# A change to a kernel

A Trainium2 kernel in Tile. Each change is traced through the code before it is run; then its result is given, and at the end why.

## The inputs

From the reference program:

~~~python
kernel_name = 'mk_cond_seq_d1_seqx_r2_82b53c'
~~~

The reference program's inputs, by name, type and shape:

~~~text
x: float32 [32, 128, 512]
cond_1024: float32 [32, 512]
mask_BxS_bk0: bool [32, 128]
L0_cond_ada_w: float32 [512, 1536]
L0_cond_ada_b: float32 [1536]
L0_cond_ssm_w1: float32 [512, 512]
L0_cond_ssm_b1: float32 [512]
L0_cond_ssm_w2: float32 [512, 512]
L0_cond_ssm_b2: float32 [512]
L0_cond_bwd_w1: float32 [512, 512]
L0_cond_bwd_b1: float32 [512]
L0_cond_bwd_w2: float32 [512, 512]
L0_cond_bwd_b2: float32 [512]
L0_cond_ffada_w: float32 [512, 1536]
L0_cond_ffada_b: float32 [1536]
L0_cond_ff_w1: float32 [512, 1024]
L0_cond_ff_b1: float32 [1024]
L0_cond_ff_w2: float32 [1024, 512]
L0_cond_ff_b2: float32 [512]
~~~

## The kernel

This version passes the check below.

~~~python
from contextlib import ExitStack
import concourse.bass as bass
import concourse.tile as tile
from concourse import mybir
from concourse.bass import ts
from concourse.masks import make_identity
from concourse._compat import with_exitstack
F32 = mybir.dt.float32
I32 = mybir.dt.int32
U8 = mybir.dt.uint8
BF16 = mybir.dt.bfloat16
AF = mybir.ActivationFunctionType
ALU = mybir.AluOpType
AX = mybir.AxisListType
EPS = 1e-6
FAR = 8192.0
@with_exitstack
def kernel_body(
    ctx: ExitStack,
    tc: tile.TileContext,
    x: bass.AP,
    cond: bass.AP,
    mask: bass.AP,
    ada_w: bass.AP,
    ada_b: bass.AP,
    ssm_w1: bass.AP,
    ssm_b1: bass.AP,
    ssm_w2: bass.AP,
    ssm_b2: bass.AP,
    bwd_w1: bass.AP,
    bwd_b1: bass.AP,
    bwd_w2: bass.AP,
    bwd_b2: bass.AP,
    ffada_w: bass.AP,
    ffada_b: bass.AP,
    ff_w1: bass.AP,
    ff_b1: bass.AP,
    ff_w2: bass.AP,
    ff_b2: bass.AP,
    out: bass.AP,
):
    nc = tc.nc
    B, S, D = x.shape
    P = 128
    assert S == P
    G = 4
    NG = B // G
    KC = D // P
    FF = ff_w1.shape[1]
    HC = FF // P
    NS = 512
    NH = NS // 2
    NC = NS // P
    assert 2 * D == FF and G * S == 512 and D == 512 and B == 32
    T = B * S
    x_rows = x.rearrange("b s d -> (b s) d")
    out_rows = out.rearrange("b s d -> (b s) d")
    const = ctx.enter_context(tc.tile_pool(name="const", bufs=1))
    xp = ctx.enter_context(tc.tile_pool(name="xp", bufs=2 * G + 2))
    xnp = ctx.enter_context(tc.tile_pool(name="xnp", bufs=G + 2))
    xtp = ctx.enter_context(tc.tile_pool(name="xtp", bufs=2))
    hp = ctx.enter_context(tc.tile_pool(name="hp", bufs=2 * HC))
    tp = ctx.enter_context(tc.tile_pool(name="tp", bufs=4))
    stp = ctx.enter_context(tc.tile_pool(name="stp", bufs=4))
    dram = ctx.enter_context(tc.tile_pool(name="dram", bufs=1, space=bass.MemoryType.DRAM))
    ps_t = ctx.enter_context(tc.tile_pool(name="ps_t", bufs=2, space=bass.MemoryType.PSUM))
    ps_h = ctx.enter_context(tc.tile_pool(name="ps_h", bufs=3, space=bass.MemoryType.PSUM))
    ps_o = ctx.enter_context(tc.tile_pool(name="ps_o", bufs=3, space=bass.MemoryType.PSUM))
    early = ExitStack()
    adap = early.enter_context(tc.tile_pool(name="adap", bufs=KC))
    gsp = early.enter_context(tc.tile_pool(name="gsp", bufs=2))
    mask_u8 = const.tile([B, S], U8, name="mask_u8")
    nc.scalar.dma_start(mask_u8, mask)
    t_sb = tp.tile([B, D], F32, tag="t", name="t_sb")
    nc.sync.dma_start(t_sb, cond)
    def broadcast_rows(t, vec, queue):
        n = vec.shape[0] // D
        each = t.shape[0] // n
        for j in range(n):
            queue.dma_start(
                t[j * each : (j + 1) * each, :],
                vec[ts(j, D)].rearrange("(o d) -> o d", o=1).to_broadcast([each, D]),
            )
    def load_ada(w, which):
        rows = []
        for k in range(KC):
            t = adap.tile([P, 3 * D], F32, tag="ada", name=f"ada_{which}_{k}")
            nc.sync.dma_start(t, w[ts(k, P), :])
            rows.append(t)
        return rows
    modb_a = gsp.tile([3 * B, D], F32, tag="modb", name="modb_a", bufs=1)
    broadcast_rows(modb_a, ada_b, nc.scalar)
    n_bias = 2 * KC + HC
    bias_rows = const.tile([n_bias, P], F32, name="bias_rows")
    at = 0
    col = {}
    for key, vec in (("ssm1", ssm_b1), ("bwd1", bwd_b1), ("ff1", ff_b1)):
        n = vec.shape[0] // P
        nc.scalar.dma_start(bias_rows[at : at + n, :], vec.rearrange("(c p) -> c p", p=P))
        col[key] = at
        at += n
    w1 = const.tile([P, KC, FF], F32, name="w1")
    w2 = const.tile([P, HC, D], F32, name="w2")
    fw1 = const.tile([P, KC, FF], F32, name="fw1")
    fw2 = const.tile([P, HC, D], F32, name="fw2")
    ada_a = load_ada(ada_w, "a")
    for j, w in enumerate((ssm_w1, bwd_w1)):
        nc.sync.dma_start(w1[:, :, ts(j, D)], w.rearrange("(k p) f -> p k f", p=P))
    for j, w in enumerate((ssm_w2, bwd_w2)):
        nc.sync.dma_start(w2[:, ts(j, KC), :], w.rearrange("(k p) f -> p k f", p=P))
    b2 = const.tile([P, D], F32, name="b2")
    b2b = tp.tile([P, D], F32, tag="t", name="b2b")
    fb2 = const.tile([P, D], F32, name="fb2")
    modb_f = gsp.tile([3 * B, D], F32, tag="modb", name="modb_f", bufs=1)
    for t, vec in ((b2, ssm_b2), (b2b, bwd_b2), (modb_f, ffada_b), (fb2, ff_b2)):
        broadcast_rows(t, vec, nc.sync)
    def statistics(src, name):
        n = len(src)
        mv = stp.tile([P, n, 2], F32, tag=f"mv{n}", name=f"mv_{name}")
        for i in range(n):
            st = stp.tile([P, 6], F32, tag="st", name=f"st_{name}_{i}")
            nc.vector.bn_stats(st, src[i])
            nc.vector.bn_aggr(mv[:, i, :], st)
        ve = stp.tile([P, n], F32, tag=f"ve{n}", name=f"ve_{name}")
        nc.vector.tensor_scalar(ve, mv[:, :, 1], EPS, None, ALU.add)
        rstd = stp.tile([P, n], F32, tag=f"rstd{n}", name=f"rstd_{name}")
        nc.gpsimd.tensor_tensor(rstd, ve, half[:, :n], ALU.pow)
        return mv, rstd
    def normalise(src, name):
        mv, rstd = statistics(src, name)
        tiles = []
        for i in range(len(src)):
            t = xnp.tile([P, D], F32, tag="xn", name=f"xn_{name}_{i}")
            nc.vector.tensor_scalar(
                t, src[i], mv[:, i, 0:1], rstd[:, i : i + 1], ALU.subtract, ALU.mult
            )
            tiles.append(t)
        return tiles
    def modulated_slots(src, picked, c, mod, name):
        scale = of_slots(picked, c, mod, 1, ps_o, "o", f"sc_{name}")
        shift = of_slots(picked, c, mod, 0, ps_h, "h", f"sh_{name}")
        mv, rstd = statistics([src], name)
        t = xnp.tile([P, D], F32, tag="xn", name=f"xn_{name}")
        nc.vector.scalar_tensor_tensor(t, src, mv[:, 0, 0:1], scale, ALU.subtract, ALU.mult)
        nc.vector.scalar_tensor_tensor(t, t, rstd, shift, ALU.mult, ALU.add)
        return t
    def transposed_slots(xn, dst, name):
        ptr = ps_t.tile([P, 512], F32, tag="tr", name=f"ptr_{name}")
        for k in range(KC):
            nc.tensor.transpose(ptr[:, ts(k, P)], xn[:, ts(k, P)], ident)
        nc.scalar.copy(dst, ptr.rearrange("p (k s) -> p k s", s=P))
    def hidden(xT, n, w, bcol, func, name):
        h = []
        for f in range(HC):
            ph = ps_h.tile([P, 512], F32, tag="h", name=f"ph_{name}_{f}")
            for k in range(KC):
                nc.tensor.matmul(
                    ph[:, :n], w[:, k, ts(f, P)], xT[:, k, :], start=(k == 0), stop=(k == KC - 1)
                )
            t = hp.tile([P, G * S], F32, tag="h", name=f"h_{name}_{f}")
            nc.scalar.activation(
                t[:, :n], ph[:, :n], func, bias=biasT[:, bcol + f : bcol + f + 1]
            )
            h.append(t)
        return h
    def project(i, h, w, bias, gate, name):
        po = ps_o.tile([P, 512], F32, tag="o", name=f"po_{name}_{i}")
        for f in range(HC):
            nc.tensor.matmul(po, h[f][:, ts(i, P)], w[:, f, :], start=(f == 0), stop=(f == HC - 1))
        t = tp.tile([P, D], F32, tag="t", name=f"t_{name}_{i}")
        nc.vector.tensor_tensor(t, po, bias, ALU.add)
        nc.vector.tensor_tensor(t, t, gate, ALU.mult)
        return t
    def pick_slots(h):
        part = ts(h, NH)
        nc.vector.tensor_scalar(inside[:, part], slot_row[:, part], behind, None, ALU.is_lt)
        nc.vector.scalar_tensor_tensor(
            pick[:, part], slot_row[:, part], first, inside[:, part], ALU.is_ge, ALU.mult
        )
    def tokens_of(picked, slots, n, name):
        pl = ps_t.tile([P, 512], F32, tag="tr", name=f"pl_{name}")
        for c in range(n):
            nc.tensor.matmul(pl[:, ts(c, S)], picked[:B, ts(c, P)], rank, start=True, stop=True)
        view = pl[:, : n * S].rearrange("p (c s) -> p c s", s=S)
        before = stp.tile([P, n, S - 1], F32, tag=f"before{n}", name=f"before_{name}", bufs=1)
        nc.vector.tensor_tensor(
            before,
            view[:, :, : S - 1],
            slots.unsqueeze(2).to_broadcast([P, n, S - 1]),
            ALU.is_le,
        )
        token = stp.tile([P, n], F32, tag=f"token{n}", name=f"token_{name}", bufs=1)
        nc.vector.tensor_reduce(token, before, axis=AX.X, op=ALU.add)
        token_i = const.tile([P, n], I32, name=f"token_i_{name}")
        nc.vector.tensor_tensor(token_i, token, view[:, :, S - 1], ALU.add)
        return token_i
    def gather(dst, token_col):
        nc.gpsimd.indirect_dma_start(
            out=dst,
            out_offset=None,
            in_=x_rows,
            in_offset=bass.IndirectOffsetOnAxis(ap=token_col, axis=0),
        )
    xc = []
    def find_slots(h):
        part = slice(h * NC // 2, (h + 1) * NC // 2)
        return tokens_of(pick[:, ts(h, NH)], slot_col[:, part], NC // 2, f"s{h}")
    def gather_slots(token_i):
        for c in range(NC // 2):
            t = xp.tile([P, D], F32, tag="x", name=f"xc_{len(xc)}")
            gather(t, token_i[:, c : c + 1])
            xc.append(t)
    def modulation(rows, modb, which):
        nc.vector.tensor_scalar(modb[B : 2 * B], modb[B : 2 * B], 1.0, None, ALU.add)
        pm = ps_o.tile([P, 512], F32, tag="o", name=f"pm_{which}")
        for k in range(KC):
            for j in range(3):
                nc.tensor.matmul(
                    pm[ts(j, B), :],
                    sT[:, k, :],
                    rows[k][:, ts(j, D)],
                    start=(k == 0),
                    stop=(k == KC - 1),
                )
        mod = const.tile([3 * B, D], F32, name=f"mod_{which}")
        nc.vector.tensor_tensor(mod, pm[: 3 * B, :], modb, ALU.add)
        return mod
    def of_slots(picked, c, mod, j, pool, tag, name):
        t = pool.tile([P, 512], F32, tag=tag, name=name)
        nc.tensor.matmul(
            t, picked[ts(j, B), ts(c, P)], mod[ts(j, B), :], start=True, stop=True
        )
        return t
    gates = {}
    def prepared(h):
        xT = xtp.tile([P, KC, NS], F32, tag="xT", name=f"xT_s{h}")[:, :, :NH]
        for c in range(NC // 2):
            at = h * (NC // 2) + c
            t = modulated_slots(xc[at], pick, at, mod1, f"s{at}")
            gate = of_slots(pick, at, mod1, 2, ps_o, "o", f"gate_s{at}")
            transposed_slots(t, xT[:, :, ts(c, P)], f"s{at}")
            gates[at] = gsp.tile([P, D], F32, tag="gs", name=f"gs_{at}")
            nc.scalar.copy(gates[at], gate)
        return xT
    def finish_slots(h, h1):
        for c in range(NC // 2):
            at = h * (NC // 2) + c
            t = project(c, h1, w2, b2, gates[at], f"s{at}")
            nc.vector.tensor_tensor(t, t, xc[at], ALU.add)
            nc.sync.dma_start(x1_rows[ts(at, P), :], t)
    biasT = const.tile([P, n_bias], F32, name="biasT")
    x1_rows = dram.tile([NS, D], F32, name="x1_rows")
    opening = ExitStack()
    opening.enter_context(
        tc.manual_schedule(
            engines={
                mybir.EngineType.PE,
                mybir.EngineType.DVE,
                mybir.EngineType.Activation,
                mybir.EngineType.Pool,
            }
        )
    )
    ident = const.tile([P, P], F32, name="ident")
    make_identity(nc, ident)
    upper = const.tile([B, 2, 4, B], BF16, name="upper")
    nc.vector.memset(upper, 1.0)
    for j, op in enumerate((ALU.is_gt, ALU.is_ge)):
        nc.gpsimd.affine_select(
            out=upper[:, j],
            in_=upper[:, j],
            compare_op=op,
            fill=0.0,
            base=0,
            pattern=[[0, 4], [1, B]],
            channel_multiplier=-1,
        )
    lower = const.tile([P, P], BF16, name="lower")
    nc.vector.memset(lower, 1.0)
    nc.gpsimd.affine_select(
        out=lower,
        in_=lower,
        compare_op=ALU.is_ge,
        fill=0.0,
        base=0,
        pattern=[[1, P]],
        channel_multiplier=-1,
    )
    slot_row = const.tile([P, NS], F32, name="slot_row")
    nc.gpsimd.iota(
        slot_row,
        pattern=[[1, NS]],
        base=0,
        channel_multiplier=0,
        allow_small_or_imprecise_dtypes=True,
    )
    slot_col = const.tile([P, NC], F32, name="slot_col")
    nc.gpsimd.iota(
        slot_col,
        pattern=[[P, NC]],
        base=0,
        channel_multiplier=1,
        allow_small_or_imprecise_dtypes=True,
    )
    rank = const.tile([B, S], F32, name="rank")
    nc.gpsimd.iota(
        rank[:, S - 1 : S],
        pattern=[[0, 1]],
        base=0,
        channel_multiplier=S,
        allow_small_or_imprecise_dtypes=True,
    )
    half = const.tile([P, G], F32, name="half")
    nc.vector.memset(half, -0.5)
    mask_f = const.tile([B, S], F32, name="mask_f")
    nc.vector.tensor_copy(mask_f, mask_u8)
    count = const.tile([B, 1], BF16, name="count")
    with nc.allow_low_precision(reason="whole numbers up to 128"):
        nc.vector.tensor_reduce(count, mask_f, axis=AX.X, op=ALU.add)
    pb = ps_t.tile([P, 512], F32, tag="tr", name="pb")
    nc.tensor.transpose(pb[:, :B], mask_f, ident[:B, :B])
    for j in range(2):
        nc.tensor.matmul(
            pb[:, B + j : B + j + 1],
            upper[:, j].rearrange("p c b -> p (c b)"),
            count,
            start=True,
            stop=True,
        )
    edges = const.tile([P, 2], F32, name="edges")
    nc.vector.tensor_copy(edges, pb[:, B : B + 2])
    first, behind = (edges[:, j : j + 1] for j in range(2))
    maskT = const.tile([P, B], BF16, name="maskT")
    nc.vector.tensor_copy(maskT, pb[:, :B])
    pg = ps_t.tile([P, 512], F32, tag="tr", name="pg")
    nc.tensor.matmul(pg[:B, :S], maskT, lower, start=True, stop=True)
    inside = tp.tile([P, NS], F32, tag="t", name="inside")
    pick = const.tile([P, NS], F32, name="pick")
    pick_slots(0)
    nc.vector.tensor_scalar(rank[:, : S - 1], pg[:B, : S - 1], first[:B], None, ALU.add)
    token_i = find_slots(0)
    s_sb = tp.tile([B, D], F32, tag="t", name="s_sb")
    nc.scalar.activation(s_sb, t_sb, AF.Silu)
    warm = stp.tile([1, 1], F32, tag="warm", name="warm", bufs=1)
    nc.scalar.activation(warm, s_sb[0:1, 0:1], AF.Gelu)
    sT = const.tile([P, KC, B], F32, name="sT")
    ptr = ps_t.tile([P, 512], F32, tag="tr", name="ptr_s")
    for k in range(KC):
        nc.tensor.transpose(ptr[:, ts(k, B)], s_sb[:, ts(k, P)], ident[:B, :B])
    nc.scalar.copy(sT.rearrange("p k b -> p (k b)"), ptr[:, : KC * B])
    gather_slots(token_i)
    pick_slots(1)
    every = const.tile([B, 2, P], BF16, name="every")
    nc.vector.memset(every, 1.0)
    nc.gpsimd.affine_select(
        out=every[:, 1],
        in_=every[:, 1],
        compare_op=ALU.is_gt,
        fill=0.0,
        base=2 * G,
        pattern=[[0, P]],
        channel_multiplier=-1,
    )
    mod1 = modulation(ada_a, modb_a, "a")
    xT_s = prepared(0)
    token_i = find_slots(1)
    gather_slots(token_i)
    ptr = ps_t.tile([P, 512], F32, tag="tr", name="ptr_b")
    nc.tensor.transpose(ptr[:, :n_bias], bias_rows, ident[:n_bias, :n_bias])
    nc.scalar.copy(biasT, ptr[:, :n_bias])
    h1 = hidden(xT_s, NH, w1, col["ssm1"], AF.Gelu, "s0")
    xT_s = prepared(1)
    nc.vector.tensor_tensor(b2, b2, b2b, ALU.add)
    finish_slots(0, h1)
    slot_of = const.tile([B, S], F32, name="slot_of")
    nc.vector.tensor_scalar(slot_of, pg[:B, :S], first[:B], -1.0 - FAR, ALU.add, ALU.add)
    nc.vector.tensor_tensor(slot_of, slot_of, mask_f, ALU.mult)
    nc.vector.tensor_scalar(slot_of, slot_of, FAR, None, ALU.add)
    pp = ps_t.tile([P, 512], F32, tag="tr", name="pp")
    nc.tensor.transpose(pp[:, :B], slot_of, ident[:B, :B])
    slot_i = const.tile([P, B], I32, name="slot_i")
    nc.vector.tensor_copy(slot_i, pp[:, :B])
    ffada_f = load_ada(ffada_w, "f")
    nc.sync.dma_start(fw1, ff_w1.rearrange("(k p) f -> p k f", p=P))
    nc.sync.dma_start(fw2, ff_w2.rearrange("(k p) f -> p k f", p=P))
    mod2 = modulation(ffada_f, modb_f, "f")
    modT = const.tile([P, KC, 3 * B], F32, name="modT")
    ptr = ps_t.tile([P, 512], F32, tag="tr", name="ptr_mod")
    for k in range(KC):
        nc.tensor.transpose(
            ptr[:, ts(k, 3 * B)], mod2[:, ts(k, P)], ident[: 3 * B, : 3 * B]
        )
    nc.vector.tensor_copy(modT.rearrange("p k c -> p (k c)"), ptr[:, : KC * 3 * B])
    gate_rows = dram.tile([B, D], F32, name="gate_rows")
    nc.gpsimd.dma_start(gate_rows, mod2[2 * B : 3 * B, :])
    pt = ps_t.tile([P, 512], F32, tag="tr", name="pt")
    for j in range(2):
        nc.tensor.matmul(pt[:, j : j + 1], every[:, j], count, start=True, stop=True)
    totals = const.tile([P, 2], F32, name="totals")
    nc.vector.tensor_copy(totals, pt[:, :2])
    total = totals[:, 0:1]
    start_at = const.tile([P, 1], F32, name="start_at")
    nc.vector.tensor_scalar(
        start_at, totals[:, 1:2], float(NH), -float(NS - NH), ALU.is_gt, ALU.mult
    )
    nc.vector.tensor_scalar(start_at, start_at, float(NS), None, ALU.add)
    more_f = const.tile([P, 1], F32, name="more_f")
    nc.vector.tensor_tensor(more_f, total, start_at, ALU.subtract)
    nc.vector.tensor_scalar(more_f, more_f, float(P - 1), 0.0, ALU.add, ALU.max)
    more_i = const.tile([P, 1], I32, name="more_i")
    nc.vector.tensor_copy(more_i, more_f)
    nc.vector.tensor_scalar(more_i, more_i, 7, None, ALU.logical_shift_right)
    row_l = const.tile([P, P], F32, name="row_l")
    nc.vector.tensor_scalar(row_l, slot_row[:, :P], start_at, None, ALU.add)
    col_l = const.tile([P, 1], F32, name="col_l")
    nc.vector.tensor_scalar(col_l, slot_col[:, 0:1], start_at, None, ALU.add)
    early.close()
    gp = ctx.enter_context(tc.tile_pool(name="gp", bufs=2))
    def load_x(g):
        tiles = []
        for i in range(G):
            b = g * G + i
            t = xp.tile([P, D], F32, tag="x", name=f"x_{g}_{i}")
            nc.sync.dma_start(t, x[b])
            tiles.append(t)
        return tiles
    def take_first_half(g, tiles):
        slots = NH if g < 2 else NS
        for i in range(G):
            b = g * G + i
            nc.gpsimd.indirect_dma_start(
                out=tiles[i],
                out_offset=None,
                in_=x1_rows[:slots, :],
                in_offset=bass.IndirectOffsetOnAxis(ap=slot_i[:, b : b + 1], axis=0),
                bounds_check=slots - 1,
                oob_is_err=False,
            )
    def transposed(g, xn):
        xT = xtp.tile([P, KC, G * S], F32, tag="xT", name=f"xT_{g}")
        for k in range(KC):
            ptr = ps_t.tile([P, 512], F32, tag="tr", name=f"ptr_{g}_{k}")
            for i in range(G):
                nc.tensor.transpose(ptr[:, ts(i, P)], xn[i][:, ts(k, P)], ident)
            for i in range(G):
                b = g * G + i
                nc.scalar.activation(
                    xT[:, k, ts(i, P)],
                    ptr[:, ts(i, P)],
                    AF.Identity,
                    bias=modT[:, k, b : b + 1],
                    scale=modT[:, k, B + b : B + b + 1],
                )
        return xT
    def gate_tiles(g):
        t = gp.tile([P, G, D], F32, tag="gate", name=f"gate_{g}")
        nc.gpsimd.dma_start(
            t, gate_rows[g * G : (g + 1) * G, :].unsqueeze(0).to_broadcast([P, G, D])
        )
        return t
    xt = load_x(0)
    take_first_half(0, xt)
    h1 = hidden(xT_s, NH, w1, col["ssm1"], AF.Gelu, "s1")
    xT = transposed(0, normalise(xt, "0"))
    finish_slots(1, h1)
    opening.close()
    for g in range(NG):
        if g + 1 < NG:
            xt_next = load_x(g + 1)
            take_first_half(g + 1, xt_next)
        gate = gate_tiles(g)
        h2 = hidden(xT, G * S, fw1, col["ff1"], AF.Gelu_apprx_tanh, f"f{g}")
        if g + 1 < NG:
            xT = transposed(g + 1, normalise(xt_next, f"{g + 1}"))
        for i in range(G):
            t = project(i, h2, fw2, fb2, gate[:, i, :], f"f{g}")
            nc.vector.tensor_tensor(xt[i], xt[i], t, ALU.add)
            nc.sync.dma_start(out[g * G + i], xt[i])
        if g + 1 < NG:
            xt = xt_next
    more = nc.values_load(
        more_i[0:1, 0:1],
        min_val=0,
        max_val=(T - NH) // P,
        skip_runtime_bounds_check_because="it is (the masked tokens - start + 127) / 128, at least 0",
    )
    with tc.For_i(0, more, 1):
        in_l = stp.tile([P, P], F32, tag="in_l", name="in_l", bufs=1)
        nc.vector.tensor_scalar(in_l, row_l, behind, None, ALU.is_lt)
        pick_l = stp.tile([P, P], F32, tag="pick_l", name="pick_l", bufs=1)
        nc.vector.scalar_tensor_tensor(pick_l, row_l, first, in_l, ALU.is_ge, ALU.mult)
        tok_i = tokens_of(pick_l, col_l, 1, "l")
        none = stp.tile([P, 1], F32, tag="none", name="none", bufs=1)
        nc.vector.tensor_scalar(none, col_l, total, FAR, ALU.is_ge, ALU.mult)
        to_i = stp.tile([P, 1], I32, tag="to_i", name="to_i", bufs=1)
        nc.vector.tensor_tensor(to_i, none, tok_i, ALU.add)
        xl = xp.tile([P, D], F32, tag="x", name="xl")
        gather(xl, tok_i)
        for half_no, (mod, wa, wb, bias, bcol, func) in enumerate(
            (
                (mod1, w1, w2, b2, col["ssm1"], AF.Gelu),
                (mod2, fw1, fw2, fb2, col["ff1"], AF.Gelu_apprx_tanh),
            )
        ):
            xn_l = modulated_slots(xl, pick_l, 0, mod, f"l{half_no}")
            xT_l = xtp.tile([P, KC, P], F32, tag="xTl", name=f"xT_l{half_no}", bufs=1)
            transposed_slots(xn_l, xT_l, f"l{half_no}")
            h_l = hidden(xT_l, P, wa, bcol, func, f"l{half_no}")
            gate_l = of_slots(pick_l, 0, mod, 2, ps_h, "h", f"gate_l{half_no}")
            t = project(0, h_l, wb, bias, gate_l, f"l{half_no}")
            nc.vector.tensor_tensor(xl, xl, t, ALU.add)
        nc.gpsimd.indirect_dma_start(
            out=out_rows,
            out_offset=bass.IndirectOffsetOnAxis(ap=to_i, axis=0),
            in_=xl,
            in_offset=None,
            bounds_check=T - 1,
            oob_is_err=False,
        )
        nc.vector.tensor_scalar(row_l, row_l, float(P), None, ALU.add)
        nc.vector.tensor_scalar(col_l, col_l, float(P), None, ALU.add)
_INS = [
    "x",
    "cond_1024",
    "mask_BxS_bk0",
    "L0_cond_ada_w",
    "L0_cond_ada_b",
    "L0_cond_ssm_w1",
    "L0_cond_ssm_b1",
    "L0_cond_ssm_w2",
    "L0_cond_ssm_b2",
    "L0_cond_bwd_w1",
    "L0_cond_bwd_b1",
    "L0_cond_bwd_w2",
    "L0_cond_bwd_b2",
    "L0_cond_ffada_w",
    "L0_cond_ffada_b",
    "L0_cond_ff_w1",
    "L0_cond_ff_b1",
    "L0_cond_ff_w2",
    "L0_cond_ff_b2",
]
_OUTS = [((32, 128, 512), "float32")]
def kernel(**inputs):
    import numpy as _np
    import concourse.bacc as _bacc
    import concourse.tile as _tile
    from concourse import mybir as _mybir
    from concourse.bass_utils import run_bass_kernel_spmd as _run
    nc = _bacc.Bacc("TRN2", target_bir_lowering=False, num_devices=1)
    arrays, args = {}, []
    for name in _INS:
        a = _np.ascontiguousarray(inputs[name])
        arrays[f"in_{name}_dram"] = a
        args.append(nc.dram_tensor(f"in_{name}_dram", a.shape, _mybir.dt.from_np(a.dtype), kind="ExternalInput").ap())
    for i, (shape, dtype) in enumerate(_OUTS):
        dt = _mybir.dt.from_np(_np.dtype(dtype))
        args.append(nc.dram_tensor(f"out_{i}_dram", shape, dt, kind="ExternalOutput").ap())
    with _tile.TileContext(nc) as tc:
        kernel_body(tc, *args)
    r = _run(nc, [arrays], core_ids=[0])
    got = tuple(r.results[0][f"out_{i}_dram"] for i in range(len(_OUTS)))
    return got[0]
~~~

## The check

Each version is built for the chip and then run in the instruction-level simulator with its race detector on. The run must end, and the outputs must be finite and agree with the reference within bounds. A version can fail by a data race, a semaphore race, a deadlock, NaN or inf, wrong values, a read of memory that it has not written, or a refusal by the build. The simulator fills memory that was never written with NaN and refuses most reads of bytes that still belong to an earlier tile. Tile gives a tile its slot at its first write; tiles of one tag take their slots in the order in which the code first writes them, while other ready work may be reordered; a deadlock over slots is found when the kernel is built.

## Change 1, to the kernel above

~~~diff
--- before.py
+++ after.py
@@ -67,7 +67,7 @@
     ps_h = ctx.enter_context(tc.tile_pool(name="ps_h", bufs=3, space=bass.MemoryType.PSUM))
     ps_o = ctx.enter_context(tc.tile_pool(name="ps_o", bufs=3, space=bass.MemoryType.PSUM))
     early = ExitStack()
-    adap = early.enter_context(tc.tile_pool(name="adap", bufs=KC))
+    adap = early.enter_context(tc.tile_pool(name="adap", bufs=1))
     gsp = early.enter_context(tc.tile_pool(name="gsp", bufs=2))
     mask_u8 = const.tile([B, S], U8, name="mask_u8")
     nc.scalar.dma_start(mask_u8, mask)
@@ -81,39 +81,37 @@
                 t[j * each : (j + 1) * each, :],
                 vec[ts(j, D)].rearrange("(o d) -> o d", o=1).to_broadcast([each, D]),
             )
-    def load_ada(w, which):
-        rows = []
+    def load_ada(w, which, split):
+        t = adap.tile([P, KC, 3 * D], F32, tag="ada", name=f"ada_{which}")
         for k in range(KC):
-            t = adap.tile([P, 3 * D], F32, tag="ada", name=f"ada_{which}_{k}")
-            nc.sync.dma_start(t, w[ts(k, P), :])
-            rows.append(t)
-        return rows
+            nc.sync.dma_start(t[:, k, :split], w[ts(k, P), :split])
+        if split < 3 * D:
+            nc.sync.dma_start(
+                t[:, :, split:], w[:, split:].rearrange("(k p) d -> p k d", p=P)
+            )
+        return t
     modb_a = gsp.tile([3 * B, D], F32, tag="modb", name="modb_a", bufs=1)
-    broadcast_rows(modb_a, ada_b, nc.scalar)
     n_bias = 2 * KC + HC
     bias_rows = const.tile([n_bias, P], F32, name="bias_rows")
-    at = 0
-    col = {}
-    for key, vec in (("ssm1", ssm_b1), ("bwd1", bwd_b1), ("ff1", ff_b1)):
-        n = vec.shape[0] // P
-        nc.scalar.dma_start(bias_rows[at : at + n, :], vec.rearrange("(c p) -> c p", p=P))
-        col[key] = at
-        at += n
+    col = {"ssm1": 0, "bwd1": KC, "ff1": 2 * KC}
     w1 = const.tile([P, KC, FF], F32, name="w1")
     w2 = const.tile([P, HC, D], F32, name="w2")
     fw1 = const.tile([P, KC, FF], F32, name="fw1")
     fw2 = const.tile([P, HC, D], F32, name="fw2")
-    ada_a = load_ada(ada_w, "a")
+    ada_a = load_ada(ada_w, "a", 2 * D)
     for j, w in enumerate((ssm_w1, bwd_w1)):
         nc.sync.dma_start(w1[:, :, ts(j, D)], w.rearrange("(k p) f -> p k f", p=P))
     for j, w in enumerate((ssm_w2, bwd_w2)):
         nc.sync.dma_start(w2[:, ts(j, KC), :], w.rearrange("(k p) f -> p k f", p=P))
+    ada_f = load_ada(ffada_w, "f", 3 * D)
     b2 = const.tile([P, D], F32, name="b2")
     b2b = tp.tile([P, D], F32, tag="t", name="b2b")
     fb2 = const.tile([P, D], F32, name="fb2")
     modb_f = gsp.tile([3 * B, D], F32, tag="modb", name="modb_f", bufs=1)
     for t, vec in ((b2, ssm_b2), (b2b, bwd_b2), (modb_f, ffada_b), (fb2, ff_b2)):
         broadcast_rows(t, vec, nc.sync)
+    nc.sync.dma_start(fw1, ff_w1.rearrange("(k p) f -> p k f", p=P))
+    nc.sync.dma_start(fw2, ff_w2.rearrange("(k p) f -> p k f", p=P))
     def statistics(src, name):
         n = len(src)
         mv = stp.tile([P, n, 2], F32, tag=f"mv{n}", name=f"mv_{name}")
@@ -136,9 +134,7 @@
             )
             tiles.append(t)
         return tiles
-    def modulated_slots(src, picked, c, mod, name):
-        scale = of_slots(picked, c, mod, 1, ps_o, "o", f"sc_{name}")
-        shift = of_slots(picked, c, mod, 0, ps_h, "h", f"sh_{name}")
+    def modulated(src, scale, shift, name):
         mv, rstd = statistics([src], name)
         t = xnp.tile([P, D], F32, tag="xn", name=f"xn_{name}")
         nc.vector.scalar_tensor_tensor(t, src, mv[:, 0, 0:1], scale, ALU.subtract, ALU.mult)
@@ -149,9 +145,9 @@
         for k in range(KC):
             nc.tensor.transpose(ptr[:, ts(k, P)], xn[:, ts(k, P)], ident)
         nc.scalar.copy(dst, ptr.rearrange("p (k s) -> p k s", s=P))
-    def hidden(xT, n, w, bcol, func, name):
+    def hidden(xT, n, w, bcol, func, name, parts=range(HC)):
         h = []
-        for f in range(HC):
+        for f in parts:
             ph = ps_h.tile([P, 512], F32, tag="h", name=f"ph_{name}_{f}")
             for k in range(KC):
                 nc.tensor.matmul(
@@ -210,44 +206,34 @@
             t = xp.tile([P, D], F32, tag="x", name=f"xc_{len(xc)}")
             gather(t, token_i[:, c : c + 1])
             xc.append(t)
-    def modulation(rows, modb, which):
-        nc.vector.tensor_scalar(modb[B : 2 * B], modb[B : 2 * B], 1.0, None, ALU.add)
-        pm = ps_o.tile([P, 512], F32, tag="o", name=f"pm_{which}")
+    def modulation(pm, mod, ada, modb, lo, hi):
         for k in range(KC):
-            for j in range(3):
+            for j in range(lo, hi):
                 nc.tensor.matmul(
                     pm[ts(j, B), :],
                     sT[:, k, :],
-                    rows[k][:, ts(j, D)],
+                    ada[:, k, ts(j, D)],
                     start=(k == 0),
                     stop=(k == KC - 1),
                 )
-        mod = const.tile([3 * B, D], F32, name=f"mod_{which}")
-        nc.vector.tensor_tensor(mod, pm[: 3 * B, :], modb, ALU.add)
-        return mod
+        rows = slice(lo * B, hi * B)
+        nc.vector.tensor_tensor(mod[rows], pm[rows], modb[rows], ALU.add)
     def of_slots(picked, c, mod, j, pool, tag, name):
         t = pool.tile([P, 512], F32, tag=tag, name=name)
         nc.tensor.matmul(
             t, picked[ts(j, B), ts(c, P)], mod[ts(j, B), :], start=True, stop=True
         )
         return t
-    gates = {}
-    def prepared(h):
-        xT = xtp.tile([P, KC, NS], F32, tag="xT", name=f"xT_s{h}")[:, :, :NH]
-        for c in range(NC // 2):
-            at = h * (NC // 2) + c
-            t = modulated_slots(xc[at], pick, at, mod1, f"s{at}")
-            gate = of_slots(pick, at, mod1, 2, ps_o, "o", f"gate_s{at}")
-            transposed_slots(t, xT[:, :, ts(c, P)], f"s{at}")
-            gates[at] = gsp.tile([P, D], F32, tag="gs", name=f"gs_{at}")
-            nc.scalar.copy(gates[at], gate)
-        return xT
-    def finish_slots(h, h1):
-        for c in range(NC // 2):
-            at = h * (NC // 2) + c
-            t = project(c, h1, w2, b2, gates[at], f"s{at}")
-            nc.vector.tensor_tensor(t, t, xc[at], ALU.add)
-            nc.sync.dma_start(x1_rows[ts(at, P), :], t)
+    def slot_part(at, j, pool, tag):
+        return of_slots(pick, at, mod1, j, pool, tag, f"part{j}_s{at}")
+    def keep_gate(at, gate):
+        t = gsp.tile([P, D], F32, tag="gs", name=f"gs_{at}")
+        nc.scalar.copy(t, gate)
+        return t
+    def finish_slots(at, h1, gate):
+        t = project(at % (NC // 2), h1, w2, b2, gate, f"s{at}")
+        nc.vector.tensor_tensor(t, t, xc[at], ALU.add)
+        nc.sync.dma_start(x1_rows[ts(at, P), :], t)
     biasT = const.tile([P, n_bias], F32, name="biasT")
     x1_rows = dram.tile([NS, D], F32, name="x1_rows")
     opening = ExitStack()
@@ -338,18 +324,39 @@
     pick = const.tile([P, NS], F32, name="pick")
     pick_slots(0)
     nc.vector.tensor_scalar(rank[:, : S - 1], pg[:B, : S - 1], first[:B], None, ALU.add)
-    token_i = find_slots(0)
     s_sb = tp.tile([B, D], F32, tag="t", name="s_sb")
     nc.scalar.activation(s_sb, t_sb, AF.Silu)
-    warm = stp.tile([1, 1], F32, tag="warm", name="warm", bufs=1)
-    nc.scalar.activation(warm, s_sb[0:1, 0:1], AF.Gelu)
     sT = const.tile([P, KC, B], F32, name="sT")
-    ptr = ps_t.tile([P, 512], F32, tag="tr", name="ptr_s")
+    ptr = ps_o.tile([P, 512], F32, tag="o", name="ptr_s")
     for k in range(KC):
         nc.tensor.transpose(ptr[:, ts(k, B)], s_sb[:, ts(k, P)], ident[:B, :B])
     nc.scalar.copy(sT.rearrange("p k b -> p (k b)"), ptr[:, : KC * B])
+    broadcast_rows(modb_a, ada_b, nc.scalar)
+    for key, vec in (("ssm1", ssm_b1), ("bwd1", bwd_b1), ("ff1", ff_b1)):
+        n = vec.shape[0] // P
+        nc.scalar.dma_start(
+            bias_rows[col[key] : col[key] + n, :], vec.rearrange("(c p) -> c p", p=P)
+        )
+    warm = stp.tile([1, 1], F32, tag="warm", name="warm", bufs=1)
+    nc.scalar.activation(warm, s_sb[0:1, 0:1], AF.Gelu)
+    token_i = find_slots(0)
     gather_slots(token_i)
     pick_slots(1)
+    slot_of = const.tile([B, S], F32, name="slot_of")
+    nc.vector.tensor_scalar(slot_of, pg[:B, :S], first[:B], -1.0 - FAR, ALU.add, ALU.add)
+    nc.vector.tensor_tensor(slot_of, slot_of, mask_f, ALU.mult)
+    nc.vector.tensor_scalar(slot_of, slot_of, FAR, None, ALU.add)
+    mod1 = const.tile([3 * B, D], F32, name="mod1")
+    nc.vector.tensor_scalar(modb_a[B : 2 * B], modb_a[B : 2 * B], 1.0, None, ALU.add)
+    pm = ps_o.tile([P, 512], F32, tag="o", name="pm_ss")
+    modulation(pm, mod1, ada_a, modb_a, 0, 2)
+    rows = [(slot_part(c, 1, ps_o, "o"), slot_part(c, 0, ps_h, "h")) for c in range(2)]
+    pm = ps_o.tile([P, 512], F32, tag="o", name="pm_g")
+    xT_s = xtp.tile([P, KC, NS], F32, tag="xT", name="xT_s0")[:, :, :NH]
+    xT_t = xtp.tile([P, KC, NS], F32, tag="xT", name="xT_s1")[:, :, :NH]
+    xn_s = [modulated(xc[0], *rows[0], "s0")]
+    xn_s.append(modulated(xc[1], *rows[1], "s1"))
+    modulation(pm, mod1, ada_a, modb_a, 2, 3)
     every = const.tile([B, 2, P], BF16, name="every")
     nc.vector.memset(every, 1.0)
     nc.gpsimd.affine_select(
@@ -361,29 +368,38 @@
         pattern=[[0, P]],
         channel_multiplier=-1,
     )
-    mod1 = modulation(ada_a, modb_a, "a")
-    xT_s = prepared(0)
+    transposed_slots(xn_s[0], xT_s[:, :, ts(0, P)], "s0")
     token_i = find_slots(1)
     gather_slots(token_i)
+    transposed_slots(xn_s[1], xT_s[:, :, ts(1, P)], "s1")
     ptr = ps_t.tile([P, 512], F32, tag="tr", name="ptr_b")
     nc.tensor.transpose(ptr[:, :n_bias], bias_rows, ident[:n_bias, :n_bias])
+    nc.tensor.transpose(ptr[:, n_bias : n_bias + B], slot_of, ident[:B, :B])
     nc.scalar.copy(biasT, ptr[:, :n_bias])
-    h1 = hidden(xT_s, NH, w1, col["ssm1"], AF.Gelu, "s0")
-    xT_s = prepared(1)
+    slot_i = const.tile([P, B], I32, name="slot_i")
+    nc.vector.tensor_copy(slot_i, ptr[:, n_bias : n_bias + B])
+    h1 = []
+    gs = []
+    xn_s = []
+    for c in range(2):
+        h1 += hidden(xT_s, NH, w1, 0, AF.Gelu, "s0", range(4 * c, 4 * c + 3))
+        rows = slot_part(2 + c, 1, ps_o, "o"), slot_part(2 + c, 0, ps_o, "o")
+        gs.append(keep_gate(c, slot_part(c, 2, ps_o, "o")))
+        xn_s.append(modulated(xc[2 + c], *rows, f"s{2 + c}"))
+        h1 += hidden(xT_s, NH, w1, 0, AF.Gelu, "s0", range(4 * c + 3, 4 * c + 4))
+        if c == 1:
+            transposed_slots(xn_s[0], xT_t[:, :, ts(0, P)], "s2")
     nc.vector.tensor_tensor(b2, b2, b2b, ALU.add)
-    finish_slots(0, h1)
-    slot_of = const.tile([B, S], F32, name="slot_of")
-    nc.vector.tensor_scalar(slot_of, pg[:B, :S], first[:B], -1.0 - FAR, ALU.add, ALU.add)
-    nc.vector.tensor_tensor(slot_of, slot_of, mask_f, ALU.mult)
-    nc.vector.tensor_scalar(slot_of, slot_of, FAR, None, ALU.add)
-    pp = ps_t.tile([P, 512], F32, tag="tr", name="pp")
-    nc.tensor.transpose(pp[:, :B], slot_of, ident[:B, :B])
-    slot_i = const.tile([P, B], I32, name="slot_i")
-    nc.vector.tensor_copy(slot_i, pp[:, :B])
-    ffada_f = load_ada(ffada_w, "f")
-    nc.sync.dma_start(fw1, ff_w1.rearrange("(k p) f -> p k f", p=P))
-    nc.sync.dma_start(fw2, ff_w2.rearrange("(k p) f -> p k f", p=P))
-    mod2 = modulation(ffada_f, modb_f, "f")
+    finish_slots(0, h1, gs[0])
+    transposed_slots(xn_s[1], xT_t[:, :, ts(1, P)], "s3")
+    mod2 = const.tile([3 * B, D], F32, name="mod2")
+    nc.vector.tensor_scalar(modb_f[B : 2 * B], modb_f[B : 2 * B], 1.0, None, ALU.add)
+    pm = ps_o.tile([P, 512], F32, tag="o", name="pm_f")
+    modulation(pm, mod2, ada_f, modb_f, 0, 3)
+    gate_rows = dram.tile([B, D], F32, name="gate_rows")
+    nc.gpsimd.dma_start(gate_rows, mod2[2 * B : 3 * B, :])
+    finish_slots(1, h1, gs[1])
+    gs = [keep_gate(c, slot_part(c, 2, ps_o, "o")) for c in (2, 3)]
     modT = const.tile([P, KC, 3 * B], F32, name="modT")
     ptr = ps_t.tile([P, 512], F32, tag="tr", name="ptr_mod")
     for k in range(KC):
@@ -391,8 +407,6 @@
             ptr[:, ts(k, 3 * B)], mod2[:, ts(k, P)], ident[: 3 * B, : 3 * B]
         )
     nc.vector.tensor_copy(modT.rearrange("p k c -> p (k c)"), ptr[:, : KC * 3 * B])
-    gate_rows = dram.tile([B, D], F32, name="gate_rows")
-    nc.gpsimd.dma_start(gate_rows, mod2[2 * B : 3 * B, :])
     pt = ps_t.tile([P, 512], F32, tag="tr", name="pt")
     for j in range(2):
         nc.tensor.matmul(pt[:, j : j + 1], every[:, j], count, start=True, stop=True)
@@ -436,9 +450,8 @@
                 bounds_check=slots - 1,
                 oob_is_err=False,
             )
-    def transposed(g, xn):
-        xT = xtp.tile([P, KC, G * S], F32, tag="xT", name=f"xT_{g}")
-        for k in range(KC):
+    def transposed(g, xn, xT, blocks):
+        for k in blocks:
             ptr = ps_t.tile([P, 512], F32, tag="tr", name=f"ptr_{g}_{k}")
             for i in range(G):
                 nc.tensor.transpose(ptr[:, ts(i, P)], xn[i][:, ts(k, P)], ident)
@@ -451,7 +464,6 @@
                     bias=modT[:, k, b : b + 1],
                     scale=modT[:, k, B + b : B + b + 1],
                 )
-        return xT
     def gate_tiles(g):
         t = gp.tile([P, G, D], F32, tag="gate", name=f"gate_{g}")
         nc.gpsimd.dma_start(
@@ -460,9 +472,13 @@
         return t
     xt = load_x(0)
     take_first_half(0, xt)
-    h1 = hidden(xT_s, NH, w1, col["ssm1"], AF.Gelu, "s1")
-    xT = transposed(0, normalise(xt, "0"))
-    finish_slots(1, h1)
+    h1 = hidden(xT_t, NH, w1, 0, AF.Gelu, "s1")
+    xn = normalise(xt, "0")
+    xT = xtp.tile([P, KC, G * S], F32, tag="xT", name="xT_0")
+    transposed(0, xn, xT, range(2))
+    finish_slots(2, h1, gs[0])
+    transposed(0, xn, xT, range(2, KC))
+    finish_slots(3, h1, gs[1])
     opening.close()
     for g in range(NG):
         if g + 1 < NG:
@@ -471,7 +487,8 @@
         gate = gate_tiles(g)
         h2 = hidden(xT, G * S, fw1, col["ff1"], AF.Gelu_apprx_tanh, f"f{g}")
         if g + 1 < NG:
-            xT = transposed(g + 1, normalise(xt_next, f"{g + 1}"))
+            xT = xtp.tile([P, KC, G * S], F32, tag="xT", name=f"xT_{g + 1}")
+            transposed(g + 1, normalise(xt_next, f"{g + 1}"), xT, range(KC))
         for i in range(G):
             t = project(i, h2, fw2, fb2, gate[:, i, :], f"f{g}")
             nc.vector.tensor_tensor(xt[i], xt[i], t, ALU.add)
@@ -502,7 +519,9 @@
                 (mod2, fw1, fw2, fb2, col["ff1"], AF.Gelu_apprx_tanh),
             )
         ):
-            xn_l = modulated_slots(xl, pick_l, 0, mod, f"l{half_no}")
+            scale = of_slots(pick_l, 0, mod, 1, ps_o, "o", f"sc_l{half_no}")
+            shift = of_slots(pick_l, 0, mod, 0, ps_h, "h", f"sh_l{half_no}")
+            xn_l = modulated(xl, scale, shift, f"l{half_no}")
             xT_l = xtp.tile([P, KC, P], F32, tag="xTl", name=f"xT_l{half_no}", bufs=1)
             transposed_slots(xn_l, xT_l, f"l{half_no}")
             h_l = hidden(xT_l, P, wa, bcol, func, f"l{half_no}")
~~~

### Trace

1. The diff, in order.
 - Pool `adap`: `bufs=KC` becomes 1.
 - `load_ada`: one tile `[P, KC, 3 * D]`, tag `ada`, column loads split.
 - `broadcast_rows(modb_a, ...)` and the `bias_rows` loads leave the top; `col` becomes constants.
 - `ada_f`, `fw1`, `fw2` loads move up on the sync queue.
 - `modulated` takes scale and shift; `hidden` takes `parts`.
 - `modulation` works on row blocks lo..hi of `pm` and `mod`.
 - `prepared` becomes `slot_part` and `keep_gate`; `finish_slots` handles one slot tile.
 - `ptr_s` moves to `ps_o`; the `modb_a` and bias loads reappear after `sT`; `warm`, `find_slots(0)` follow; `slot_of` moves up.
 - The schedule of hidden, gates and transposes is interleaved; `ptr_b` also holds the slot transpose.
 - `transposed` takes `xT` and blocks; the tail loop calls `of_slots` itself.

2. Space for `ada`. Before: 4 slots of 1536 × 4 = 6144 bytes, 24576 per partition. After: one slot of 4 × 1536 × 4 = 24576. No growth. The split loads cover columns 0..1023 per k, then 1024..1535 for all k; with `split` = 1536 the k loop alone fills `ada_f`. All bytes are written.

3. `ada` at one slot: `ada_a` is written first, `ada_f` second. `ada_f` waits until `modulation(pm, mod1, ada_a, modb_a, 2, 3)` has read `ada_a`. Could sync loads behind `ada_f` stall that? `b2b` shares tag `t` with `inside` and `s_sb`, which come after it, and `s_sb` feeds `sT`. The sync engine is not among the `manual_schedule` engines, so the ready `b2b` load can go ahead of the blocked `ada_f`. Four `t` slots hold `t_sb`, `b2b`, `inside`, `s_sb`. This place alone does not force a cycle.

4. Bias columns: `ssm_b1` and `bwd_b1` have 512 values, 4 rows each, `ff_b1` 8. `col` = 0, 4, 8 matches `KC` = 4 and the old running count; `n_bias` = 16. `bias_rows` is written before the `ptr_b` transpose. The `ptr_b` columns 16..47 take the slot transpose: 48 of 512, inside one bank, disjoint, each a transpose that accumulates nothing. Closed.

5. The tag `modb`. Both tiles use it in `gsp` with one slot: `modb_a = gsp.tile([3 * B, D], F32, tag="modb", name="modb_a", bufs=1)` and `modb_f = gsp.tile(..., tag="modb", name="modb_f", bufs=1)`. A tile takes its slot at its first write, in the order in which the code writes them. Which is first now?
 - Before: `broadcast_rows(modb_a, ada_b, nc.scalar)` stood right after the `tile()` call, ahead of the loop that writes `modb_f`. The order was `modb_a`, then `modb_f`.
 - After: the loop `for t, vec in ((b2, ssm_b2), (b2b, bwd_b2), (modb_f, ffada_b), (fb2, ff_b2))` still runs at the top and writes `modb_f`. The `modb_a` write now follows `sT`, inside the opening. The order is `modb_f`, then `modb_a`; the earlier `tile()` call gives `modb_a` nothing.

6. Release of that slot. `modb_f` is read last by `modulation(pm, mod2, ada_f, modb_f, 0, 3)`, on the vector engine, after `tensor_scalar(modb_f[B : 2 * B], ...)`. Only then may `modb_a` be written. Before these two, the vector stream holds `tensor_scalar(modb_a[B : 2 * B], ...)` and the `mod1` adds. DVE is in the `manual_schedule` set, so it keeps code order. Hence:
 - `modb_a` loads wait for the release of `modb_f`;
 - `modb_f`'s reads stand behind `modb_a`'s reads on DVE;
 - `modb_a`'s reads wait for `modb_a`'s loads.
 
 The ring is closed. Can reordering escape it? The sync load of `modb_f` needs nothing but its slot, which is empty at the start; and the order of first writes within the tag is fixed even if it is delayed. A second chain agrees: `mod2`'s matmuls need `ada_f`, which needs `ada_a` freed by PE's third-row matmuls; these follow `slot_part` matmuls that read `mod1`, which needs `modb_a`. PE, too, keeps code order.

7. Does another path let `modb_a` start, such as its queue? `nc.scalar.dma_start` sits on Activation, also in the manual set; it blocks there, and the later `warm`, biases and GELUs queue behind it. Nothing on those engines ahead of the loads touches `modb_f`. No release exists before the block.

8. Remaining places.
 - `modulation` rows 0..63 and 64..95 start at partitions 0 and 64; all three operands share the start. The +1 on `modb_a[32:64]` precedes the first add.
 - `ps_o` has 3 slots: in the opening `ptr_s`, `pm_ss`, `part1_s0`, `part1_s1`, `pm_g`; `pm_g` takes a slot whose reader (the `mod1` add) already stands earlier. In the c loop two rows plus one gate are 3, each read soon after.
 - `ps_h`: the two shift tiles leave one slot, and are read by `modulated` before `hidden`.
 - `gs`: two slots; `gs_2` and `gs_3` come after `finish_slots(1, ...)` has read `gs_1`.
 - `xT`: `xT_s`, `xT_t`, then `xT_0` in `xT_s`'s slot after the first `hidden`.
 - `modulated` reads one PSUM tensor per instruction, `scale` then `shift`, within the Trainium skill's PSUM page, which allows a VectorE instruction one tensor input from PSUM.
 
 None of these fails ahead of step 6.

9. Weighing. The `ada` sharing rests on reordering that sync allows. The `modb` inversion rests on the fixed order of first writes and on two engines with fixed streams, so it holds on every schedule. Slot allocation happens when the kernel is built, so the cycle should be found there, ahead of any value being computed: a deadlock over the one `modb` slot is expected.

Verdict before the run: it deadlocks (chance of passing: 4 in 100).

### Result

The version deadlocked.

~~~text
DeadlockException: Deadlock detected!
Tile ada_f_113 (needed by I-114, InstDMACopy from kernel.py::87) is waiting for a slot of tag 'ada' of pool 'adap' (bufs=1); all of that tag's slots are held by ada_a_103.
Tile modb_a_97 (needed by I-182, InstDMACopy from kernel.py::80) is waiting for a slot of tag 'modb' of pool 'gsp' (bufs=1); all of that tag's slots are held by modb_f_121.
If the tiles on a line above must be live at the same time, raise bufs= for their tag or give some of them another tag.
  line 578, in kernel: with _tile.TileContext(nc) as tc:
~~~

## Trying a fix

Steps 5 and 6 found this: `modb_f_121` holds the only `modb` slot, so I-182, the `modb_a_97` load, waits forever. The `ada_f_113` wait for `ada_a_103` follows from it. The `modb_f` load must come after the uses of `modb_a`.

~~~diff
--- before.py
+++ after.py
@@ -109,5 +109,5 @@
     fb2 = const.tile([P, D], F32, name="fb2")
     modb_f = gsp.tile([3 * B, D], F32, tag="modb", name="modb_f", bufs=1)
-    for t, vec in ((b2, ssm_b2), (b2b, bwd_b2), (modb_f, ffada_b), (fb2, ff_b2)):
+    for t, vec in ((b2, ssm_b2), (b2b, bwd_b2), (fb2, ff_b2)):
         broadcast_rows(t, vec, nc.sync)
     nc.sync.dma_start(fw1, ff_w1.rearrange("(k p) f -> p k f", p=P))
@@ -393,4 +393,5 @@
     finish_slots(0, h1, gs[0])
     transposed_slots(xn_s[1], xT_t[:, :, ts(1, P)], "s3")
+    broadcast_rows(modb_f, ffada_b, nc.sync)
     mod2 = const.tile([3 * B, D], F32, name="mod2")
     nc.vector.tensor_scalar(modb_f[B : 2 * B], modb_f[B : 2 * B], 1.0, None, ALU.add)
~~~

`modb_a` now takes the empty slot first, and its last DVE add stands before every use of `modb_f`. The third-row matmuls then run and release `ada_a` for `ada_f`. No SBUF is added. The remaining `ps_o`, `t` and `gs` waits have readers earlier in code order. A second fault hidden by the early build stop, in values or in a race, is the main risk. Chance of passing: 86 in 100.

The patched version passed the check.

The pass confirms that the order of first writes was the fault and that the sync loads may stay behind `ada_f` in code; the patched version was not run on a chip. The patch cures the fault, giving up the early `ffada_b` load. "The `modb_f` load must come after the uses of `modb_a`" is too strong. With one slot the load runs only after those uses, but in the code it need only stand after the first write of `modb_a`, as it did before the change; with a slot for each tile neither order is needed. By the code, no other place needs mending.

## Why change 1 failed

Tile's stated rule decides the case: tiles of one tag are first written in the order in which the code writes them. A one-slot tag therefore needs each holder's last reader to be free of any wait for the next tile, and on an engine under `manual_schedule` the code order counts as such a wait.

Before the change, `broadcast_rows(modb_a, ada_b, nc.scalar)` stood right after the `tile()` call, ahead of the loop that writes `modb_f`, and that order protected the slot.

On a chip. The build stops while the instructions are being ordered, so no program exists and nothing reaches a chip.

The trace in hindsight. The verdict before the run was right. Steps 5 and 6 decided it.

Step 8 is false at "in the opening `ptr_s`, `pm_ss`, `part1_s0`, `part1_s1`, `pm_g`": besides the c-loop tiles that it names next, `pm_f`, the `project` tiles and the two gates kept after the c loop also take tag `o` in the opening, so that list is short.

Step 3's doubt is settled. In the failed build a load written after the blocked one on the sync queue had already taken its slot, and the patched version passes with `bufs=1` for `adap` and `ada_f` still loaded at the top. The one `ada` slot forces no cycle once `modb_a` is loaded first.

To carry over. When a change moves the first write of a tile whose tag has one slot, list the first writes of that tag in code order, then check that no reader or writer of the earlier tile waits for the later tile, for example through the data it needs, through a slot of another tag, or by standing behind a write or a reader of the later tile on an engine kept in code order.
